# A change to a kernel

A Trainium2 kernel in Tile for eight cores. Each change is traced through the code before it is run; then its result is given, and at the end why.

## The inputs

From the reference program:

~~~python
kernel_name = 'mk_prb_d1_jaxref_r8_7cb9b8'
~~~

The reference program's inputs, by name, type and shape, before any split over the cores:

~~~text
L0_attn_x: bfloat16 [32, 256, 128]
L0_attn_nm_w1: bfloat16 [128, 128]
L0_attn_nm_b1: bfloat16 [128]
L0_attn_nm_w2: bfloat16 [128, 128]
L0_attn_nm_b2: bfloat16 [128]
L0_attn_q_w: bfloat16 [128, 128]
L0_attn_q_b: bfloat16 [128]
L0_attn_k_w: bfloat16 [128, 128]
L0_attn_k_b: bfloat16 [128]
L0_attn_v_w: bfloat16 [128, 128]
L0_attn_v_b: bfloat16 [128]
L0_ffn_gate_w: bfloat16 [16, 128]
L0_ffn_expert_bias: bfloat16 [16]
L0_ffn_w_gate: bfloat16 [16, 128, 128]
L0_ffn_w_up: bfloat16 [16, 128, 128]
L0_ffn_w_down: bfloat16 [16, 128, 128]
L0_ffn_shared_gate_w: bfloat16 [128, 128]
L0_ffn_shared_up_w: bfloat16 [128, 128]
L0_ffn_shared_down_w: bfloat16 [128, 128]
~~~

## The kernel

This version passes the check below.

~~~python
import concourse.bass as bass
import concourse.tile as tile
from concourse import mybir
from concourse.libnrt import PhysicalAddress
from concourse.replica_groups import get_dma_mask_from_physical, logical_to_physical_core_id
F32 = mybir.dt.float32
BF = mybir.dt.bfloat16
ALU = mybir.AluOpType
ACT = mybir.ActivationFunctionType
AX = mybir.AxisListType
ENG = mybir.EngineType
P = 128
D = 128
NE = 16
NT = 8
NC = 2
CT = 4
CH = 512
NEG = -1.0e30
EPS = 1e-5
ROUTE = 2.826
def input_shard_spec():
    return {"L0_attn_x": (("core_a", "core_b", "hbm"), None, None)}
def _full(t):
    return t[tuple(slice(None) for _ in t.shape)]
def _route(arm, src_rank, dst_rank):
    base = arm.logical - arm.logical % 8
    node = arm.pa.node_id
    src = logical_to_physical_core_id(base + src_rank, node)
    dst = logical_to_physical_core_id(base + dst_rank, node)
    pa = PhysicalAddress.from_phys(dst, node)
    return pa, get_dma_mask_from_physical(src, dst)
def kernel(tc: tile.TileContext, ins: dict, outs: list) -> None:
    nc = tc.nc
    out = outs[0]
    A = lambda n: _full(ins["L0_attn_" + n])
    Fn = lambda n: _full(ins["L0_ffn_" + n])
    from contextlib import ExitStack
    with ExitStack() as es:
        cst = es.enter_context(tc.tile_pool(name="cst", bufs=1))
        wk = es.enter_context(tc.tile_pool(name="wk", bufs=3))
        dr = es.enter_context(tc.tile_pool(name="dr", bufs=1, space=bass.MemoryType.DRAM))
        ps = es.enter_context(tc.tile_pool(name="ps", bufs=1, space=bass.MemoryType.PSUM))
        es.enter_context(tc.manual_schedule())
        def bank(tag, dt=F32, n=512, p=P):
            return ps.tile([p, n], dt, name="b" + tag, tag=tag, bufs=2)
        x_sb = cst.tile([P, NT, D], BF, name="x_sb")
        xd = A("x").flatten_outer_dims().rearrange("(t p) d -> p t d", t=NT)
        aw = cst.tile([P, 5, D], BF, name="aw")
        w1, w2, qw, kw, vw = [aw[:, i, :] for i in range(5)]
        gw_n = cst.tile([NE, D], BF, name="gw_n")
        brow = cst.tile([3, D], BF, name="brow")
        vrow = cst.tile([1, D + NE], BF, name="vrow")
        warm = cst.tile([1, 1], F32, name="warm")
        nc.vector.memset(warm[:], 1.0)
        nc.scalar.activation(out=warm[:], in_=warm[:], func=ACT.Sqrt)
        shw = cst.tile([P, 3, D], BF, name="shw")
        names = [("shared_gate_w", "w_gate"), ("shared_up_w", "w_up"), ("shared_down_w", "w_down")]
        wt = [cst.tile([P, NE, D], BF, name=f"wt{k}") for k in range(3)]
        def wdma(k, q):
            src = Fn(names[k][1])[8 * q:8 * q + 8].rearrange("e i d -> (e i) d")
            dst = wt[k][:, 8 * q:8 + 8 * q, :].rearrange("p e i -> p (e i)").unsqueeze(1)
            nc.sync.dma_start_transpose(out=dst, in_=src)
        for t in (0, 2):
            nc.sync.dma_start(out=x_sb[:, t:t + 2, :], in_=xd[:, t:t + 2, :])
        nc.sync.dma_start(out=x_sb[:, 4:8, :], in_=xd[:, 4:8, :])
        nc.scalar.dma_start(out=qw, in_=A("q_w")[:, :])
        nc.scalar.dma_start(out=kw, in_=A("k_w")[:, :])
        nc.scalar.dma_start(out=vw, in_=A("v_w")[:, :])
        nc.scalar.dma_start(out=vrow[:, 0:D], in_=A("v_b").unsqueeze(0))
        nc.sync.dma_start(out=w1, in_=A("nm_w1")[:, :])
        for k in range(2):
            nc.sync.dma_start(out=shw[:, k, :], in_=Fn(names[k][0])[:, :])
        wdma(0, 0)
        wdma(1, 0)
        nc.sync.dma_start(out=shw[:, 2, :], in_=Fn(names[2][0])[:, :])
        wdma(2, 0)
        xm = cst.tile([P, CT, 2 * D], BF, name="xm")
        nc.sync.dma_start(out=xm[:], in_=A("x").flatten_outer_dims().rearrange("(b p j) d -> p b (j d)", b=CT, j=2))
        for k in range(3):
            wdma(k, 1)
        idf = cst.tile([P, P], F32, name="idf")
        nc.vector.memset(idf[:], 0.0)
        mhalf = cst.tile([P, CT], F32, name="mhalf")
        nc.gpsimd.memset(mhalf[:], -0.5)
        eps_t = cst.tile([P, 1], F32, name="eps_t")
        nc.gpsimd.memset(eps_t[:], EPS)
        wz = cst.tile([P, CH], BF, name="wz")
        nc.vector.memset(wz[:], 0.0)
        ones = cst.tile([1, P], BF, name="ones")
        nc.gpsimd.memset(ones[:], 1.0)
        nc.gpsimd.affine_select(out=idf[:], in_=idf[:], compare_op=ALU.not_equal, fill=1.0,
                                base=0, pattern=[[-1, P]], channel_multiplier=1)
        idb = cst.tile([P, P], BF, name="idb")
        nc.vector.tensor_copy(out=idb[:], in_=idf[:])
        nc.gpsimd.dma_start(out=w2, in_=A("nm_w2")[:, :])
        for i, n in enumerate(["nm_b1", "nm_b2", "q_b"]):
            nc.gpsimd.dma_start(out=brow[i:i + 1, :], in_=A(n).unsqueeze(0))
        nc.gpsimd.dma_start(out=gw_n[:], in_=Fn("gate_w")[:, :])
        nc.gpsimd.dma_start(out=vrow[:, D:D + NE], in_=Fn("expert_bias").unsqueeze(0))
        KW = 160
        masks = []
        for s in range(2):
            mk = cst.tile([P, KW], F32, name=f"mask{s}")
            nc.gpsimd.memset(mk[:], 0.0)
            masks.append(mk)
        KS = 352
        pz = cst.tile([P, 3 * 512 + 2 * KS], BF, name="pz")
        pz5 = pz[:, 0:4 * 512].rearrange("p (b k) -> p b k", b=4)
        nc.vector.memset(pz5[:, :, KW:KS], 0.0)
        def pzt(t):
            return pz[:, t * 256:(t + 1) * 256]
        wb = bank("y")
        def spin(k, n=CH):
            for _ in range(k):
                nc.tensor.matmul(wb[:, 0:n], lhsT=wz[:, 0:P], rhs=wz[:, 0:n], start=True, stop=True, skip_group_check=True)
        xh = cst.tile([P, NC, CH], BF, name="xh")
        xl = cst.tile([P, NC, CH], BF, name="xl")
        xb = cst.tile([P, CT, 2 * D], F32, name="xb")
        ebias = cst.tile([P, NE], F32, name="ebias")
        ct_dr = dr.tile([NC, NE, CH], BF, name="ct_dr")
        cb = [cst.tile([P, NE, CH], BF, name=f"cb{c}") for c in range(NC)]
        scale = 1.0 / float(D) ** 0.5
        S = [dict() for _ in range(NC)]
        def tl(c, shape, dt, name):
            t = cst.tile(shape, dt, name=f"{name}{c}")
            S[c][name] = t
            return t
        wts = cst.tile([P, 3, D], BF, name="wts")
        st = cst.tile([P, NT, 6], F32, name="st")
        mv = cst.tile([P, NT, 2], F32, name="mv")
        sd = cst.tile([P, NT], F32, name="sd")
        rs = cst.tile([P, NT], F32, name="rs")
        xn = cst.tile([P, NT, D], F32, name="xn")
        def stats(t0, t1):
            for t in range(t0, t1):
                nc.vector.bn_stats(out=st[:, t, :], in_=x_sb[:, t, :])
                if t > t0:
                    nc.vector.bn_aggr(out=mv[:, t - 1, :], in_=st[:, t - 1, :])
            nc.vector.bn_aggr(out=mv[:, t1 - 1, :], in_=st[:, t1 - 1, :])
        nm = cst.tile([P, NT], F32, name="nm")
        def xnorm_pool(t):
            nc.gpsimd.tensor_scalar(out=xn[:, t, :], in0=x_sb[:, t, :], scalar1=nm[:, t:t + 1],
                                    scalar2=rs[:, t:t + 1], op0=ALU.add, op1=ALU.mult)
        def xnorm(t, eng):
            eng.tensor_scalar(out=xn[:, t, :], in0=x_sb[:, t, :], scalar1=mv[:, t, 0:1],
                              scalar2=rs[:, t:t + 1], op0=ALU.subtract, op1=ALU.mult)
        def trans(c):
            tp = bank("g")
            for t in range(CT):
                nc.tensor.transpose(tp[:, t * P:(t + 1) * P], xn[:, c * CT + t, :], idf[:])
            nc.scalar.copy(out=xh[:, c, :], in_=tp[:])
            return tp
        def low(c, tp):
            nc.vector.tensor_tensor(out=xl[:, c, :], in0=tp[:], in1=xh[:, c, :], op=ALU.subtract)
        def hid_hi(c):
            hp = bank("p")
            nc.tensor.matmul(hp[:], lhsT=w1, rhs=xh[:, c, :], start=True, stop=False)
            return hp
        def hid_lo(c, hp):
            nc.tensor.matmul(hp[:], lhsT=w1, rhs=xl[:, c, :], start=False, stop=True)
            hT = tl(c, [P, CH], BF, "hT")
            nc.scalar.activation(out=hT[:], in_=hp[:], func=ACT.Relu, bias=bcf[:, 0:1])
        def gate_mm(c, tag):
            gp = bank(tag)
            for t in range(CT):
                sl = slice(t * P, (t + 1) * P)
                o = gp[:, t * NE:(t + 1) * NE]
                nc.tensor.matmul(o, lhsT=xh[:, c, sl], rhs=gwt[:], start=(t == 0), stop=False, skip_group_check=True)
                nc.tensor.matmul(o, lhsT=xl[:, c, sl], rhs=gwt[:], start=False, stop=True, skip_group_check=True)
            sg = tl(c, [P, CT, NE], F32, "sg")
            nc.scalar.activation(out=sg[:].rearrange("p t e -> p (t e)"), in_=gp[:, 0:CT * NE], func=ACT.Tanh, scale=0.5)
        def gate_sel(c):
            sg = S[c]["sg"]
            eng = nc.vector if c == 0 else nc.gpsimd
            eng.tensor_scalar(out=sg[:], in0=sg[:], scalar1=0.5, scalar2=0.5, op0=ALU.mult, op1=ALU.add)
            yield
            sel = tl(c, [P, CT, NE], F32, "sel")
            eng.tensor_tensor(out=sel[:], in0=sg[:], in1=ebias[:].unsqueeze(1).to_broadcast([P, CT, NE]), op=ALU.add)
            yield
            m8 = tl(c, [P, CT, 8], F32, "m8")
            rep = tl(c, [P, CT, NE], F32, "rep")
            for t in range(CT):
                nc.vector.max(out=m8[:, t, :], in_=sel[:, t, :])
            for t in range(CT):
                nc.vector.match_replace(out=rep[:, t, :], in_to_replace=m8[:, t, :], in_values=sel[:, t, :], imm_value=-3.0e38)
            yield
            nc.vector.scalar_tensor_tensor(out=rep[:], in0=rep[:], scalar=-2.9e38, in1=sg[:], op0=ALU.is_lt, op1=ALU.mult)
            yield
            sm = tl(c, [P, CT], F32, "sm")
            nc.vector.tensor_reduce(out=sm[:], in_=rep[:], axis=AX.X, op=ALU.add)
            yield
            nc.vector.reciprocal(out=sm[:], in_=sm[:])
            yield
            cw = tl(c, [P, CT, NE], BF, "cw")
            nc.vector.scalar_tensor_tensor(out=cw[:], in0=rep[:], scalar=ROUTE,
                                           in1=sm[:].unsqueeze(2).to_broadcast([P, CT, NE]), op0=ALU.mult, op1=ALU.mult)
            yield
            tb = bank("y", BF, 1024)
            for t in range(CT):
                nc.tensor.transpose(tb[0:NE, t * P:(t + 1) * P], cw[:, t, :], idb[:])
            if c == 0:
                nc.tensor.transpose(tb[:, 4 * P:5 * P], shw[:, 2, :], idb[:])
            yield
            ctt = tl(c, [NE, CH], BF, "ctt")
            nc.vector.tensor_copy(out=ctt[:], in_=tb[0:NE, 0:CH])
            if c == 0:
                nc.scalar.copy(out=wts[:, 2, :], in_=tb[:, 4 * P:5 * P])
            (nc.gpsimd if c == 0 else nc.sync).dma_start(out=ct_dr[c], in_=ctt[:])
            near = 6 if c == 0 else 0
            for e in range(near):
                nc.sync.dma_start(out=cb[c][:, e, :], in_=ctt[e:e + 1, :].unsqueeze(1).broadcast_to([1, P, CH]))
            for a, b in ((6, 9), (9, 12), (12, 16)) if c == 0 else ((0, 4), (4, 8), (8, 12), (12, 16)):
                nc.sync.dma_start(out=cb[c][:, a:b, :], in_=ct_dr[c][a:b].unsqueeze(0).broadcast_to([P, b - a, CH]))
            yield
        def step(g, n=1):
            for _ in range(n):
                next(g, None)
        def query(c):
            hT = S[c]["hT"]
            qp = bank("p")
            nc.tensor.matmul(qp[:], lhsT=a_hi[:], rhs=hT[:], start=True, stop=False)
            nc.tensor.matmul(qp[:], lhsT=a_lo[:], rhs=hT[:], start=False, stop=True)
            qT = tl(c, [P, CH], BF, "qT")
            nc.scalar.activation(out=qT[:], in_=qp[:], func=ACT.Identity, bias=cq[:])
        def value(c):
            hT = S[c]["hT"]
            vp = bank("p")
            for t in range(CT):
                nc.tensor.matmul(vp[:, t * P:(t + 1) * P], lhsT=hT[:, t * P:(t + 1) * P], rhs=wv[:],
                                 start=(t == 0), stop=True, skip_group_check=True)
            v = S[c]["v"]
            nc.scalar.copy(out=v[:, :, 0:D], in_=vp[:].rearrange("p (t d) -> p t d", t=CT))
        def score_mm(c, b, tag):
            hT, qT = S[c]["hT"], S[c]["qT"]
            sp = bank(tag)
            for s in range(2):
                t = 2 * b + s
                k0 = b * 256 + (96 if s else 0)
                nc.tensor.matmul(sp[:, s * KW:(s + 1) * KW], lhsT=qT[:, t * P:(t + 1) * P], rhs=hT[:, k0:k0 + KW],
                                 start=(s == 0), stop=True, skip_group_check=True)
            return sp
        def score_max(c, b, sp):
            mx, sc = S[c]["mx"], S[c]["sc"]
            for s in range(2):
                t = 2 * b + s
                nc.vector.tensor_tensor_reduce(out=sc[:, t, :], in0=sp[:, s * KW:(s + 1) * KW], in1=masks[s][:], scale=1.0,
                                               scalar=-3.0e38, op0=ALU.add, op1=ALU.max, accum_out=mx[:, t:t + 1])
        def score_sub(c, b):
            ts = slice(2 * b, 2 * b + 2)
            sc = S[c]["sc"][:, ts, :]
            nc.gpsimd.tensor_tensor(out=sc, in0=sc, in1=S[c]["mx"][:, ts].unsqueeze(2).to_broadcast([P, 2, KW]), op=ALU.subtract)
        def soft_exp(c, b):
            o = (2 * c + b) * 512
            dst = pz[:, o:o + 2 * KS].rearrange("p (s k) -> p s k", s=2)[:, :, 0:KW]
            nc.scalar.activation(out=dst, in_=S[c]["sc"][:, 2 * b:2 * b + 2, :], func=ACT.Exp, scale=scale)
        pT = cst.tile([P, 2, NC * CH], BF, name="pT")
        p_dr = dr.tile([NC, CH, 256], BF, name="p_dr")
        def probs_t():
            for c in range(NC):
                nc.sync.dma_start(out=p_dr[c].rearrange("(t p) k -> p t k", t=CT),
                                  in_=pz[:, c * CT * 256:(c + 1) * CT * 256].rearrange("p (t k) -> p t k", t=CT))
            for c in range(NC):
                nc.sync.dma_start_transpose(out=pT[:, :, c * CH:(c + 1) * CH], in_=p_dr[c])
        def attend(c, b):
            pv = bank("p")
            for t in range(2):
                for k in range(2):
                    nc.tensor.matmul(pv[:, t * (D + 1):(t + 1) * (D + 1)], lhsT=pT[:, k, c * CH + b * 256 + t:c * CH + (b + 1) * 256:2], rhs=S[c]["v"][:, 2 * b + k, :],
                                     start=(t == 0 and k == 0), stop=(k == 1), skip_group_check=True)
            rv = cst.tile([P, 2], F32, name=f"rv{c}{b}")
            pw = pv[:, 0:2 * (D + 1)].rearrange("p (t d) -> p t d", t=2)
            nc.vector.reciprocal(out=rv[:], in_=pw[:, :, D])
            for t in range(2):
                o = xb[:, 2 * c + b, t * D:(t + 1) * D]
                nc.vector.scalar_tensor_tensor(out=o, in0=pw[:, t, 0:D], scalar=rv[:, t:t + 1], in1=o, op0=ALU.mult, op1=ALU.add)
        for c in range(NC):
            tl(c, [P, CT], F32, "mx")
            tl(c, [P, CT, KW], F32, "sc")
            v = tl(c, [P, CT, D + 1], BF, "v")
        PIECES = [(0, 0, 4), (1, 0, 2), (1, 2, 2)]
        NP = len(PIECES)
        recv = [cst.tile([P, 8, n * D], BF, name=f"recv{m}") for m, (_, _, n) in enumerate(PIECES)]
        res = [cst.tile([P, n // 2, 2 * D], BF, name=f"res{m}") for m, (_, _, n) in enumerate(PIECES)]
        od = _full(out).flatten_outer_dims().rearrange("(r t) d -> r t d", r=8)
        cc = None
        def open_cc():
            nonlocal cc
            cc = es.enter_context(tc.collective(replica_groups=[list(range(8))], shared_outs=[r_[:] for r_ in recv], sems=NP + 3))
        yc = [None] * NP
        blocks = [(0, [0], (0, 0, 4)), (1, [0], (1, 0, 4))]
        for m, (c, ft, n) in enumerate(PIECES):
            per = CT // n
            for i in range(NE // per):
                ge = list(range(1 + per * i, 1 + per * (i + 1)))
                split = m == NP - 1 and ge[-1] == NE
                blocks += [(m, [e], PIECES[m]) for e in ge] if split else [(m, ge, PIECES[m])]
        NB = len(blocks)
        H = [None] * NB
        XC = [None] * NB
        BOTH = (15, 21, 25, 31, 33)
        POOLED = [b for b in range(13, NB) if b == 13 or b % 2 == 0 or b in BOTH or b >= NB - 4]
        EVAC = [2, 3, 4] + [b for b in range(9, NB) if b != 12 and (b not in POOLED or b in BOTH)]
        def scale_in(b):
            m, ge, (c, ft, n) = blocks[b]
            N, W = n * P, len(ge) * n * P
            tok = slice(ft * P, ft * P + N)
            xc = wk.tile([P, CH], BF, name="xc", bufs=6)
            nc.gpsimd.tensor_tensor(out=xc[:, 0:W].rearrange("p (e t) -> p e t", t=N),
                                    in0=xh[:, c, tok].unsqueeze(1).to_broadcast([P, len(ge), N]),
                                    in1=cb[c][:, ge[0] - 1:ge[-1], tok], op=ALU.mult)
            XC[b] = xc
        UB = [None] * NB
        UP = [None] * NB
        def proj(b, k, o):
            m, ge, (c, ft, n) = blocks[b]
            N = n * P
            tok = slice(ft * P, ft * P + N)
            for i, e in enumerate(ge):
                src = XC[b][:, i * N:(i + 1) * N] if k == 1 and b in POOLED else xh[:, c, tok]
                nc.tensor.matmul(o[:, i * N:(i + 1) * N], lhsT=wt[k][:, e - 1, :] if e else wts[:, k, :], rhs=src,
                                 start=(i == 0), stop=True, skip_group_check=True)
        GP = [None] * NB
        def gate_proj(b):
            GP[b] = bank("g")
            proj(b, 0, GP[b])
        def up_mm(b, tag):
            UP[b] = bank(tag)
            proj(b, 1, UP[b])
        def gu(b, late=False):
            m, ge, (c, ft, n) = blocks[b]
            N, W = n * P, len(ge) * n * P
            tok = slice(ft * P, ft * P + N)
            if GP[b] is None:
                gate_proj(b)
            gp = GP[b]
            if UP[b] is None:
                up_mm(b, "u" if b % 2 == 0 or b < 13 else "p")
            up = UP[b]
            s = wk.tile([P, CH], BF, name="s", bufs=4)
            nc.scalar.activation(out=s[:, 0:W], in_=gp[:, 0:W], func=ACT.Silu)
            UB[b] = (s, up, W)
            if not late:
                uev(b)
        def uev(b):
            s, up, W = UB[b]
            if b in EVAC:
                u_ = wk.tile([P, CH], BF, name="ub", bufs=4)
                nc.scalar.copy(out=u_[:, 0:W], in_=up[:, 0:W])
                UB[b] = (s, u_, W)
        def hm(b, eng=nc.vector):
            s, u_, W = UB[b]
            if b == 1:
                h = cst.tile([P, CH], BF, name="hs")
            else:
                h = wk.tile([P, CH], BF, name="h", bufs=12)
            eng.tensor_tensor(out=h[:, 0:W], in0=s[:, 0:W], in1=u_[:, 0:W], op=ALU.mult)
            H[b] = h
        def resid(b):
            nc.gpsimd.tensor_tensor(out=xb[:, b, :], in0=xm[:, b, :], in1=bv[:], op=ALU.add)
        def combine(b, eng=nc.vector):
            m, ge, (c, ft, n) = blocks[b]
            if ge[0] == 0 or b in POOLED:
                return
            N, W = n * P, len(ge) * n * P
            h2 = wk.tile([P, CH], BF, name="h2", bufs=8)
            eng.tensor_tensor(out=h2[:, 0:W].rearrange("p (e t) -> p e t", t=N), in0=H[b][:, 0:W].rearrange("p (e t) -> p e t", t=N),
                              in1=cb[c][:, ge[0] - 1:ge[-1], ft * P:ft * P + N], op=ALU.mult)
            H[b] = h2
        def y_bank(m):
            if yc[m] is None:
                yc[m] = bank("y")
                return True
            return False
        def down(b):
            m, ge, (c, ft, n) = blocks[b]
            N = n * P
            if b == 1:
                return
            if b > 1 and m > 0 and yc[m] is None:
                y_bank(m)
                for t in range(n):
                    o = ((PIECES[m][1] + t) // 2) * 2 * P + t % 2
                    nc.tensor.matmul(yc[m][:, t * D:(t + 1) * D], lhsT=H[1][:, o:o + 2 * P - 1:2], rhs=wts[:, 2, :],
                                     start=(t == 0), stop=False, skip_group_check=True)
            first = y_bank(m)
            for i, e in enumerate(ge):
                for t in range(n):
                    o = i * N + (t // 2) * 2 * P + t % 2
                    nc.tensor.matmul(yc[m][:, t * D:(t + 1) * D], lhsT=H[b][:, o:o + 2 * P - 1:2], rhs=wt[2][:, e - 1, :] if e else wts[:, 2, :],
                                     start=(first and i == 0 and t == 0), stop=(e == NE), skip_group_check=True)
            if ge[-1] == NE:
                finish(m)
        def finish(m):
            c, ft, n = PIECES[m]
            N = n * P
            nb, b0 = n // 2, (c * CT + ft) // 2
            nc.vector.tensor_tensor(out=res[m][:], in0=yc[m][:, 0:n * D].rearrange("p (b e) -> p b e", b=nb),
                                    in1=xb[:, b0:b0 + nb, :], op=ALU.add)
            base = (c * CT + ft) * P
            groups = [(cc.sems[m], 1, 8)] if m < NP - 1 else [(cc.sems[m + g], r0, r1) for g, (r0, r1) in enumerate([(1, 3), (3, 5), (5, 7), (7, 8)])]
            last = m == NP - 1
            for arm in tc.SwitchCoreId(engines=[ENG.Pool, ENG.SP] + ([ENG.Activation] if last else []), n=128):
                r = arm.logical % 8
                if r == 0:
                    if m == 0:
                        cc.wait_entry_barrier(synchronizes=[r_[:] for r_ in recv])
                    for g, (sem, r0, r1) in enumerate(groups):
                        tot = sum(_route(arm, q, 0)[1].bit_count() for q in range(r0, r1))
                        cc.wait_inc(sem, tot, acquire=[recv[m][:, r0:r1, :]])
                        if g == 0:
                            nc.sync.dma_start(out=od[0, base:base + N].rearrange("(b p j) d -> p b (j d)", p=P, j=2), in_=res[m][:])
                        for b in range(nb):
                            for q0, q1 in ((1, 4), (4, 8)) if m < NP - 1 else ((r0, r1),):
                                (nc.scalar if last and g % 2 else nc.sync).dma_start(out=od[q0:q1, base + b * 256:base + (b + 1) * 256].rearrange("q (p j) d -> p q (j d)", j=2),
                                                  in_=recv[m][:, q0:q1, b * 2 * D:(b + 1) * 2 * D])
                else:
                    pa, mask = _route(arm, r, 0)
                    sem = [sm for sm, r0, r1 in groups if r0 <= r < r1][0]
                    cc.remote_dma(recv[m][:, r, :], res[m][:].rearrange("p b e -> p (b e)"), remote_sem=sem,
                                  pid=pa.pnc, routing_id=pa.rid, dma_engine_mask=mask)
        spin(7)
        t0 = bank("g", BF, 1024)
        nc.tensor.transpose(t0[:, 0:P], w2, idb[:])
        stats(0, 2)
        stats(2, 4)
        nc.gpsimd.tensor_scalar(out=nm[:, 0:CT], in0=mv[:, 0:CT, 0], scalar1=-1.0, scalar2=0.0, op0=ALU.mult, op1=ALU.add)
        nc.scalar.activation(out=sd[:, 0:CT], in_=mv[:, 0:CT, 1], func=ACT.Sqrt, bias=eps_t[:])
        nc.scalar.activation(out=warm[:], in_=warm[:], func=ACT.Silu)
        w2t = cst.tile([P, P], BF, name="w2t")
        nc.vector.tensor_copy(out=w2t[:], in_=t0[:, 0:P])
        spin(1)
        t1 = bank("g")
        nc.tensor.matmul(t1[:, 0:128], lhsT=qw, rhs=w2t[:], start=True, stop=True, skip_group_check=True)
        nc.tensor.matmul(t1[:, 128:256], lhsT=kw, rhs=w2t[:], start=False, stop=True, skip_group_check=True)
        nc.vector.reciprocal(out=rs[:, 0:CT], in_=sd[:, 0:CT])
        xnorm_pool(3)
        for t in (0, 1, 2):
            xnorm(t, nc.vector)
        t9 = bank("p", BF, 1024)
        nc.tensor.transpose(t9[:, 0:3], brow[:], idb[0:3, 0:3])
        nc.tensor.transpose(t9[:, 4:4 + NE], gw_n[:], idb[0:NE, 0:NE])
        bcf = cst.tile([P, 3], F32, name="bcf")
        nc.vector.tensor_copy(out=bcf[:], in_=t9[:, 0:3])
        bcol = cst.tile([P, 3], BF, name="bcol")
        nc.vector.tensor_copy(out=bcol[:], in_=t9[:, 0:3])
        gwt = cst.tile([P, NE], BF, name="gwt")
        nc.vector.tensor_copy(out=gwt[:], in_=t9[:, 4:4 + NE])
        tp0 = trans(0)
        t3 = bank("y")
        nc.tensor.matmul(t3[:, 128:256], lhsT=w2t[:], rhs=vw, start=True, stop=True, skip_group_check=True)
        nc.tensor.matmul(t3[:, 0:1], lhsT=qw, rhs=bcol[:, 1:2], start=False, stop=True, skip_group_check=True)
        t6 = bank("u", BF, 1024)
        for k in range(2):
            nc.tensor.transpose(t6[:, k * P:(k + 1) * P], shw[:, k, :], idb[:])
        b2r = cst.tile([P, P], BF, name="b2r")
        nc.gpsimd.tensor_copy(out=b2r[:], in_=bcol[:, 1:2].to_broadcast([P, P]))
        for s, mk in enumerate(masks):
            off = 32 * s
            nc.gpsimd.affine_select(out=mk[:], in_=mk[:], compare_op=ALU.is_ge, fill=NEG,
                                    base=32 - off, pattern=[[1, KW]], channel_multiplier=-1)
            nc.gpsimd.affine_select(out=mk[:], in_=mk[:], compare_op=ALU.is_ge, fill=NEG,
                                    base=32 + off, pattern=[[-1, KW]], channel_multiplier=1)
        for c in range(NC):
            nc.gpsimd.memset(S[c]["v"][:, :, D:D + 1], 1.0)
        wqk = cst.tile([P, 256], F32, name="wqk")
        nc.scalar.copy(out=wqk[:], in_=t1[:, 0:256])
        stats(4, 6)
        nc.vector.tensor_copy(out=wts[:, 0:2, :].rearrange("p k d -> p (k d)"), in_=t6[:, 0:2 * P])
        spin(1)
        hp0 = hid_hi(0)
        low(0, tp0)
        stats(6, 8)
        bq = cst.tile([P, 1], F32, name="bq")
        nc.vector.tensor_tensor(out=bq[:], in0=t3[:, 0:1], in1=bcf[:, 2:3], op=ALU.add)
        nc.vector.tensor_scalar(out=nm[:, CT:NT], in0=mv[:, CT:NT, 0], scalar1=-1.0, scalar2=None, op0=ALU.mult)
        nc.gpsimd.tensor_scalar(out=rs[:, CT:NT], in0=mv[:, CT:NT, 1], scalar1=EPS, scalar2=None, op0=ALU.add)
        nc.gpsimd.tensor_tensor(out=rs[:, CT:NT], in0=rs[:, CT:NT], in1=mhalf[:], op=ALU.pow)
        xnorm_pool(7)
        xnorm_pool(6)
        gu(0)
        hid_lo(0, hp0)
        gate_mm(0, "y")
        t2 = bank("p")
        nc.tensor.matmul(t2[:, 0:128], lhsT=wqk[:, 0:128], rhs=wqk[:, 128:256], start=True, stop=True, skip_group_check=True)
        nc.tensor.matmul(t2[:, 128:129], lhsT=wqk[:, 128:256], rhs=bq[:], start=False, stop=True, skip_group_check=True)
        gu(2)
        t4 = bank("p")
        nc.tensor.matmul(t4[:, 0:128], lhsT=b2r[:], rhs=vw, start=True, stop=False, skip_group_check=True)
        nc.tensor.matmul(t4[:, 0:128 + NE], lhsT=ones[:], rhs=vrow[:], start=False, stop=True, skip_group_check=True)
        g0, g1 = gate_sel(0), gate_sel(1)
        a_hi = cst.tile([P, P], BF, name="a_hi")
        nc.vector.tensor_copy(out=a_hi[:], in_=t2[:, 0:128])
        a_lo = cst.tile([P, P], BF, name="a_lo")
        nc.vector.tensor_tensor(out=a_lo[:], in0=t2[:, 0:128], in1=a_hi[:], op=ALU.subtract)
        cq = cst.tile([P, 1], F32, name="cq")
        nc.vector.tensor_copy(out=cq[:], in_=t2[:, 128:129])
        nc.vector.tensor_copy(out=ebias[:], in_=t4[:, 128:128 + NE])
        bv = cst.tile([P, 2 * D], F32, name="bv")
        nc.vector.tensor_copy(out=bv[:, 0:D], in_=t4[:, 0:128])
        step(g0, 2)
        for t in (4, 5):
            xnorm(t, nc.vector)
        step(g0, 1)
        hm(0)
        step(g0, 1)
        query(0)
        gu(3, late=True)
        tp1 = trans(1)
        uev(3)
        hm(2, nc.gpsimd)
        hp1 = hid_hi(1)
        low(1, tp1)
        step(g0, 3)
        wv = cst.tile([P, P], BF, name="wv")
        nc.vector.tensor_copy(out=wv[:], in_=t3[:, 128:256])
        gu(1)
        hid_lo(1, hp1)
        sp0 = score_mm(0, 0, "p")
        score_max(0, 0, sp0)
        score_sub(0, 0)
        gate_mm(1, "y")
        gate_proj(4)
        step(g0, 1)
        hm(3)
        gu(4, late=True)
        step(g0, 1)
        hm(1)
        query(1)
        uev(4)
        sp1 = score_mm(0, 1, "p")
        score_max(0, 1, sp1)
        score_sub(0, 1)
        gu(5)
        sp0 = score_mm(1, 0, "p")
        score_max(1, 0, sp0)
        score_sub(1, 0)
        hm(4)
        gu(6)
        sp1 = score_mm(1, 1, "p")
        score_max(1, 1, sp1)
        score_sub(1, 1)
        step(g1, 2)
        hm(5)
        hm(6)
        gate_proj(7)
        gate_proj(8)
        up_mm(7, "u")
        up_mm(8, "u")
        nc.gpsimd.tensor_copy(out=bv[:, D:2 * D], in_=bv[:, 0:D])
        nc.scalar.activation(out=warm[:], in_=warm[:], func=ACT.Exp)
        for c in range(NC):
            for b in range(2):
                soft_exp(c, b)
        probs_t()
        gu(7)
        gu(8)
        down(0)
        combine(2)
        combine(3)
        combine(4, nc.gpsimd)
        combine(6, nc.gpsimd)
        resid(0)
        down(2)
        down(3)
        step(g1, 1)
        combine(5)
        up_mm(9, "p")
        up_mm(10, "p")
        down(5)
        down(4)
        step(g1, 4)
        scale_in(13)
        resid(1)
        gu(9)
        hm(7)
        combine(7)
        down(6)
        gu(10)
        hm(8)
        step(g1, 2)
        combine(8)
        gu(11)
        hm(9)
        extra = {
            12: [lambda: resid(2)],
            16: [lambda: value(0)],
            13: [lambda: resid(3)],
            17: [lambda: open_cc(), lambda: attend(0, 0)],
            18: [lambda: attend(0, 1)],
            20: [lambda: value(1)],
            22: [lambda: attend(1, 0)],
            25: [lambda: attend(1, 1)],
        }
        c_at, d_at, x_at, h_at = {}, {}, {}, {}
        for b in range(NB):
            pooled = b in POOLED
            if b >= 10:
                h_at.setdefault(max(b, 10), []).append(b)
            ct_ = b + (0 if pooled else 1)
            if b < 7:
                continue
            if b > 8:
                c_at.setdefault(max(ct_, 10), []).append(b)
            lag = 4 if b == NB - 5 else 3 if b < NB - 2 else 1
            d_at.setdefault(max(ct_ + lag, max(d_at, default=0)), []).append(b)
            if pooled and b > 13:
                x_at.setdefault(max(b - 4, 10), []).append(b)
        for i in range(10, NB + 6):
            for b in x_at.get(i, []):
                scale_in(b)
            if 11 < i < NB:
                gu(i)
            for f in extra.get(i, []):
                f()
            for b in h_at.get(i, []):
                hm(b)
            for b in c_at.get(i, []):
                combine(b)
            for b in d_at.get(i, []):
                down(b)
~~~

## The check

Each version is built for the chip and then run in the instruction-level simulator with its race detector on. The run must end, and the outputs must be finite and agree with the reference within bounds. A version can fail by a data race, a semaphore race, a deadlock, NaN or inf, wrong values, a read of memory that it has not written, or a refusal by the build. The simulator fills memory that was never written with NaN and refuses most reads of bytes that still belong to an earlier tile. Tile gives a tile its slot at its first write; tiles of one tag take their slots in the order in which the code first writes them, while other ready work may be reordered; a deadlock over slots is found when the kernel is built.

## Change 1, to the kernel above

~~~diff
--- before.py
+++ after.py
@@ -212,6 +212,8 @@
                 nc.sync.dma_start(out=cb[c][:, e, :], in_=ctt[e:e + 1, :].unsqueeze(1).broadcast_to([1, P, CH]))
             for a, b in ((6, 9), (9, 12), (12, 16)) if c == 0 else ((0, 4), (4, 8), (8, 12), (12, 16)):
                 nc.sync.dma_start(out=cb[c][:, a:b, :], in_=ct_dr[c][a:b].unsqueeze(0).broadcast_to([P, b - a, CH]))
+                if (c, a) == (1, 4):
+                    probs_x()
             yield
         def step(g, n=1):
             for _ in range(n):
@@ -260,6 +262,7 @@
             for c in range(NC):
                 nc.sync.dma_start(out=p_dr[c].rearrange("(t p) k -> p t k", t=CT),
                                   in_=pz[:, c * CT * 256:(c + 1) * CT * 256].rearrange("p (t k) -> p t k", t=CT))
+        def probs_x():
             for c in range(NC):
                 nc.sync.dma_start_transpose(out=pT[:, :, c * CH:(c + 1) * CH], in_=p_dr[c])
         def attend(c, b):
@@ -321,8 +324,8 @@
                 nc.tensor.matmul(o[:, i * N:(i + 1) * N], lhsT=wt[k][:, e - 1, :] if e else wts[:, k, :], rhs=src,
                                  start=(i == 0), stop=True, skip_group_check=True)
         GP = [None] * NB
-        def gate_proj(b):
-            GP[b] = bank("g")
+        def gate_proj(b, tag="g"):
+            GP[b] = bank(tag)
             proj(b, 0, GP[b])
         def up_mm(b, tag):
             UP[b] = bank(tag)
@@ -545,6 +548,9 @@
         hm(6)
         gate_proj(7)
         gate_proj(8)
+        up_mm(9, "p")
+        up_mm(10, "p")
+        gate_proj(9, "y")
         up_mm(7, "u")
         up_mm(8, "u")
         nc.gpsimd.tensor_copy(out=bv[:, D:2 * D], in_=bv[:, 0:D])
@@ -565,8 +571,6 @@
         down(3)
         step(g1, 1)
         combine(5)
-        up_mm(9, "p")
-        up_mm(10, "p")
         down(5)
         down(4)
         step(g1, 4)
@@ -584,12 +588,11 @@
         hm(9)
         extra = {
             12: [lambda: resid(2)],
-            16: [lambda: value(0)],
-            13: [lambda: resid(3)],
-            17: [lambda: open_cc(), lambda: attend(0, 0)],
-            18: [lambda: attend(0, 1)],
-            20: [lambda: value(1)],
-            22: [lambda: attend(1, 0)],
+            17: [lambda: value(0)],
+            18: [lambda: open_cc(), lambda: attend(0, 0)],
+            19: [lambda: attend(0, 1)],
+            21: [lambda: value(1)],
+            23: [lambda: attend(1, 0)],
             25: [lambda: attend(1, 1)],
         }
         c_at, d_at, x_at, h_at = {}, {}, {}, {}
~~~

### Trace

1. The diff, in order.
 - `gate_sel`: after the DMA into `cb[1][:, 4:8, :]`, a call `probs_x()`.
 - `probs_t` is split: the stores into `p_dr` stay, the two transposes into `pT` become `probs_x`.
 - `gate_proj(b, tag="g")`: the PSUM tag becomes a parameter.
 - `up_mm(9, "p")` and `up_mm(10, "p")` move ahead of `up_mm(7, "u")`, with a new `gate_proj(9, "y")`.
 - The old `up_mm(9/10)` after `combine(5)` are deleted.
 - `extra`: 17 `value(0)`, 18 `open_cc` and `attend(0, 0)`, 19 `attend(0, 1)`, 21 `value(1)`, 23 `attend(1, 0)`; the entries for 16, 13, 20 and 22 go. 12 and 25 stay.

2. `probs_x`: is the name bound when called, and does it run once? `gate_sel` is a generator; its ninth segment for c = 1 runs in `step(g1, 2)`, after steps of 2, 1 and 4, which is long after `def probs_x()` executes. The test `(c, a) == (1, 4)` holds once: c = 0 has a = 6, 9, 12 and c = 1 has 0, 4, 8, 12. So two transposes are traced once.

3. Does `p_dr` precede its read? `probs_t()` is traced after the four `soft_exp` calls and stores both halves of `p_dr`; `step(g1, 2)` comes later. Store and transpose both sit on `nc.sync`, but queue order is not completion order: the Trainium skill says a DMA reading what an earlier DMA wrote needs the first one's completion semaphore. `p_dr` is a pool tile, so that read-after-write is tracked and the wait is generated. `pT` is first read in `attend(0, 0)` at i = 18, later in the code, and is likewise a tracked tile. Both transposes are issued from `nc.sync`, as are the `wdma` ones, so there is no second transposing stream.

4. Block numbering, for the slot traces. Blocks 0 and 1 are shared. Piece 0 gives b = 2..17 with e = b - 1. Piece 1 has two experts a block: b = 18..25. Piece 2 gives 26..32, then 33 and 34 from the split. NB = 35. POOLED holds 13, the even numbers from 14, 15, 21, 25, 31, 33 and everything from 31 on. 9, 10 and 11 are in EVAC.

5. Tag "y", two banks: does `gate_proj(9, "y")` close a cycle? The order of first writes is wb, t3, gp(0), gp(1), tb(0), GP[9], yc[0], tb(1), yc[1], yc[2].
 - GP[9] needs gp(1), read by the Tanh in `gate_mm(1, "y")`, which is earlier on ScalarE.
 - yc[0] in `down(0)` needs tb(0), read by the `ctt` copy and the `wts` copy in `step(g0, 1)`, earlier.
 - tb(1) needs GP[9], whose only reader is the Silu of `gu(9)`; that call stands before `step(g1, 2)`.
 - yc[1] is first written at `down(18)`, i = 21, in the slot left by tb(1); yc[2] takes the one freed by `finish(0)`.
 Every release is traced before the tile that needs it.

6. Tag "p": UP[9] and UP[10] follow the two score banks of c = 1, which `score_max(1, 0, sp0)` and `score_max(1, 1, sp1)` read earlier on VectorE. No other "p" tile lies between the new and the old place. Their releases are the ScalarE copies in `gu(9)` and `gu(10)`. Then UP[13] (read by `hm(13)`), UP[15] (EVAC) and, at i = 17, UP[17] then vp(0), which needs UP[15]. At 18 pv(0,0) needs UP[17], copied at 17. At 19 UP[19] needs vp(0), copied to `v` at 17, and pv(0,1) needs pv(0,0), read at 18. At 21, 23 and 25 the same pattern repeats with UP[21], UP[23] and UP[25]. No cycle appears.

7. Operands of the moved matmuls: b = 9 is e = 8, `wt[k][:, 7, :]`; b = 10 is e = 9, `wt[1][:, 8, :]`. Both come from `wdma` calls made early. `proj(9, 0, GP[9])` writes 512 fp32, one bank. 9 is not in POOLED, so the source is `xh`, already written. `gu(9)` finds GP[9] and UP[9] set and allocates neither again.

8. Order inside the new `extra`: `value(0)` at 17 precedes `attend(0, *)`; `value(1)` at 21 precedes 23. `down(17)` falls at 18 + 3 = 21, so `finish(0)` reads `xb[:, 0:2, :]` after 18 and 19, and `open_cc` at 18 precedes it. `down(25)` falls at 28, after `attend(1, 0)` at 23.

9. The removed entries, one by one. 16 `value(0)` reappears at 17; 17, 18, 20 and 22 reappear one later. 13 was `[lambda: resid(3)]`; does it reappear? The new dict has keys 12, 17, 18, 19, 21, 23, 25, and its only `resid` is `resid(2)`. Straight-line code calls `resid(0)` and `resid(1)`. No call with 3 remains.

10. Who else writes `xb[:, 3, :]`? `xb` is allocated by `cst.tile([P, CT, 2 * D], F32, name="xb")` with no memset. Its writers are `resid(b)`, covering `xb[:, b, :]`, and `attend`. `attend(1, 1)`, still at i = 25, takes `o = xb[:, 2 * c + b, ...]`, that is `xb[:, 3, 0:128]` and `xb[:, 3, 128:256]`, and runs `scalar_tensor_tensor(out=o, ..., in1=o, op1=ALU.add)`. The add reads `o` before any write has reached it. Those bytes are 256 fp32 in each partition, never written.

11. Consequence: unwritten memory is NaN, so product + NaN is NaN in `xb[:, 3, :]`. `finish(2)`, with c = 1, ft = 2, n = 2 and b0 = 3, adds it into `res[2]` and sends it to `out`. Nothing masks it.

12. Ranking. Slots, DMA order and the collective show no fault. The missing `resid(3)` is unconditional on every core and every schedule, and it is met at `attend(1, 1)` as a read of unwritten SBUF. NaN in the output is its later effect. The forecast is a failure by reading memory that was never written.

Verdict before the run: it reads memory that it has not written, or goes out of bounds (chance of passing: 3 in 100).

### Result

The version read memory that it had not written, or went out of bounds.

~~~text
concourse.bass_interp.WorkerFailure: Worker process crashed during simulation: 1 (exit code 1), 2 (exit code 1), 3 (exit code 1), 4 (exit code 1), 5 (exit code 1), 6 (exit code 1), 7 (exit code 1), 8 (exit code 1)
Worker 1 raised RuntimeError: Attempt to read data for sbuf tensor xb_168 (id: 28) accessed memory that's uninitialized
(The other workers' errors are in this exception's `raised`, and on stderr.)
~~~

## Trying a fix

Steps 9 and 10 of the trace found this fault. The tensor `xb_168` of the message is the tile `xb`; the message gives no offset, but with `resid(3)` gone only `xb[:, 3, :]` lacks a first write before `attend(1, 1)` adds to it. A repair has to restore that call ahead of i = 25.

~~~diff
--- before.py
+++ after.py
@@ -589,4 +589,5 @@
         extra = {
             12: [lambda: resid(2)],
+            13: [lambda: resid(3)],
             17: [lambda: value(0)],
             18: [lambda: open_cc(), lambda: attend(0, 0)],
~~~

`resid(3)` at i = 13 writes all 256 columns of `xb[:, 3, :]` from `xm` and `bv`, both ready by then, and Tile orders the add of `attend(1, 1)` after it. No tile is added, so space and slots stay as traced. The remaining risk is a fault in the moved transposes, the "y" and "p" banks or the later `value` and `attend` calls, which the early stop could have hidden; the trace found none. Chance of passing: 90 in 100.

The patched version passed the check.

The run confirms that restoring `13: [lambda: resid(3)]` is enough for the build and the simulator; the patched version was not run on a chip. It cures the fault, since block 3 gets its residual before the add, at the place it had before the change. It adds no other order and gives up no part of the change. The moved parts passed together, so none is proven alone. The printed code shows no other place to mend.

## Why change 1 failed

The check's rule that memory must be written before it is read decides the case: an operand that is both `out` and `in1` of an add needs an earlier writer. Before the change, the entry at key 13 of `extra` supplied it, twelve iterations ahead of `attend(1, 1)`.

A chip would give a wrong output. The add would take whatever bytes lay in SBUF, the residual would be missing, and `finish(2)` would add `xb[:, 3:4, :]` into `res[2]` and send it on to `out` (not run).

The trace in hindsight. Step 9 decided it: it listed each removed key against the new dict and found `resid(3)` without a successor. Step 10 carried it to the first read at `attend(1, 1)`.

These counts hold: 35 blocks, `down(17)` at 21, `down(25)` at 28, and nine steps of `g1`, of which the eighth writes `tb(1)` and the ninth calls `probs_x()`. Step 11's NaN in the output was not seen in a run, since the read was refused first.

The patched version differs from the failing one by the restored entry alone, so it keeps the split transposes, the new "y" tile, the moved "p" tiles and the later `extra` times. Its pass settles the questions of steps 3, 5, 6 and 8 for the build and the simulator.

To carry over. When a change renumbers a schedule table, match every removed entry to its new place; for one that has vanished, find which later read, such as an in-place add, relied on what it wrote.
